# Decoder layer: three-branch latent attention, cross-attention and a routed expert block

A Trainium2 kernel in Tile, and a series of changes to it. Each change is traced through the code, then its result is given.

The layer handles eight sequences of 256 tokens: three-branch attention over four groups of four heads, then cross-attention, then eight experts weighted by a router. Each stage is a Python generator that yields operations, and `Machine.run` advances them together, issuing the operation with the earliest modelled start and using `rank` to choose among near-ties. Matmuls write the eight PSUM banks behind `mtile`; VectorE and ScalarE evacuate them, and GpSimd works beside them on SBUF tiles; DMAs from the SP queue load inputs and weights. SBUF tiles share slots by tag, with `m.release` returning a slot in the model, and `done` with `seen` makes one generator wait until another has issued its work. Semaphores between the issued instructions are derived from the tiles that they read and write.

## The inputs

The reference program's inputs, by name, type and shape:

~~~text
x: float32 [8, 256, 256]
ctx_1024: float32 [8, 256, 256]
mask_BxS2_bf1: bool [8, 256]
L0_attn_w_cq: float32 [256, 96]
L0_attn_g_qnorm: float32 [96]
L0_attn_w_dq_nope: float32 [96, 512]
L0_attn_w_dq_rope: float32 [96, 1024]
L0_attn_w_ckv: float32 [256, 32]
L0_attn_g_kvnorm: float32 [32]
L0_attn_w_dk_nope: float32 [32, 512]
L0_attn_w_dv: float32 [32, 512]
L0_attn_w_krope: float32 [256, 64]
L0_attn_w_imp: float32 [256, 1]
L0_attn_w_selk: float32 [256, 1536]
L0_attn_w_selv: float32 [256, 512]
L0_attn_w_wink: float32 [256, 1536]
L0_attn_w_winv: float32 [256, 512]
L0_attn_w_gate: float32 [256, 3]
L0_attn_w_proj: float32 [512, 256]
L0_xattn_Wq: float32 [256, 256]
L0_xattn_bq: float32 [256]
L0_xattn_Wk: float32 [256, 256]
L0_xattn_bk: float32 [256]
L0_xattn_Wv: float32 [256, 256]
L0_xattn_bv: float32 [256]
L0_xattn_Wo: float32 [256, 256]
L0_xattn_bo: float32 [256]
L0_ffn_W1: float32 [8, 256, 1024]
L0_ffn_b1: float32 [8, 1024]
L0_ffn_W2: float32 [8, 1024, 256]
L0_ffn_b2: float32 [8, 256]
L0_ffn_Wr: float32 [256, 8]
L0_ffn_br: float32 [8]
~~~

## The kernel

This version passes the check below. Parts that the changes do not touch are left out, as marked.

~~~python
import math
from contextlib import ExitStack
import concourse.bass as bass
import concourse.tile as tile
from concourse import mybir
from concourse.masks import make_causal_mask, make_identity
from concourse._compat import with_exitstack
F32 = mybir.dt.float32
U8 = mybir.dt.uint8
U32 = mybir.dt.uint32
AF = mybir.ActivationFunctionType
ALU = mybir.AluOpType
AX = mybir.AxisListType
PSUM = bass.MemoryType.PSUM
P = 128
B, T, C = 8, 256, 256
H = 16
ROPE, NOPE, DH, VH = 64, 32, 96, 32
QL, KVL = 96, 32
KEEP = 64
HG, NHG = 4, 4
KX = T + KEEP
N0 = P + KEEP
RMS_EPS = 1e-6
LN_EPS = 1e-5
XH = 16
FILL = 1e8
E, HID = 8, 1024
NHC = HID // P
NEG = -1e30
LOWEST = -3.4028234663852886e38
QSCALE = 1.0 / math.sqrt(DH)
AHEAD = 4
ENGINES = {
# ... lines 35 to 40 left out
def free_size(ap):
    return math.prod(ap.shape[1:])
# ... lines 43 to 58 left out
ON_CHIP = (bass.MemoryType.SB, PSUM)
class Issuer:
    def __init__(self, name, engine, cost):
        self.name, self.engine, self.cost = name, engine, cost
# ... lines 63 to 73 left out
def dve_us(kind, n, kw):
    return {"bn_stats": 0.43, "bn_aggr": 0.2, "reciprocal": 0.2 + 0.005 * n}.get(kind, 0.15 + 0.00106 * n)
def act_us(kind, n, kw):
    if kind == "copy":
        return 0.17 + 0.00083 * n
    return 0.29 + 0.0008 * n + (0.22 if kw.get("accum_out") is not None else 0.0)
def pool_us(kind, n, kw):
    if kind == "tensor_tensor":
        return 1.0 if n <= 4 else 0.2 + 0.00166 * n
    return 0.2 + (0.004 if kind == "tensor_scalar" else 0.0012) * n
class Machine:
# ... lines 85 to 92 left out
    def pool(self, pool, bufs):
        def tile_(shape, tag, name, dtype=F32):
# ... lines 95 to 97 left out
            t = pool.tile(shape, dtype, tag=tag, name=name, bufs=bufs)
# ... lines 99 to 101 left out
    def release(self, *tiles):
        for t in tiles:
            name = t.tensor.name
            self.slots[self.tag[name]].append(self.touched[name])
# ... lines 106 to 118 left out
    def take(self, name):
        slots = self.slots[self.pending.pop(name)]
        self.given[name] = min(slots)
        slots.remove(min(slots))
# ... lines 123 to 162 left out
    def thread(self, rank, gen):
        self.threads.append([rank, gen, None])
    def run(self):
        threads = self.threads
        def advance(th):
            th[2] = next(th[1], None)
            if th[2] is None:
                threads.remove(th)
        for th in list(threads):
            advance(th)
        while threads:
            best = {}
            moved = False
            self.reserved = {}
            for th in sorted(threads, key=lambda th: th[0]):
                item = th[2]
                if isinstance(item, int):
                    th[0] = item
                    advance(th)
                    moved = True
                    continue
                if callable(item):
                    if item():
                        advance(th)
                        moved = True
                    continue
                ops = item if isinstance(item, tuple) else (item,)
                op = min(ops, key=lambda o: self.start(o) + o.us)
                t = self.start(op)
                if t == math.inf:
                    continue
                rank = 0 if op.engine != "PE" and any(self.tag.get(n, "") == self.urgent for n, _ in op.reads) else th[0]
                best.setdefault(op.engine, []).append((t, rank, op, th))
            if moved:
                continue
            picks = []
            for found in best.values():
                first = min(t for t, *_ in found)
                picks.append(min((x for x in found if x[0] <= first + 0.1), key=lambda x: (x[1], x[0])))
            assert picks, "no thread can go on"
            t, _, op, th = min(picks, key=lambda x: x[0])
            self.commit(op, t)
            advance(th)
@with_exitstack
def decoder_layer(ctx: ExitStack, tc: tile.TileContext, a: dict, out: bass.AP):
# ... lines 208 to 210 left out
    V = Issuer("DVE", nc.vector, dve_us)
    A = Issuer("ACT", nc.scalar, act_us)
    G = Issuer("POOL", nc.gpsimd, pool_us)
    def dma(out, in_, queue="SP"):
        engine = {"SP": nc.sync, "ACT": nc.scalar}[queue]
        on_chip = out if out.space in ON_CHIP else in_
        outs = [out] if on_chip is out else []
        ins = [in_] if on_chip is in_ else []
        size = math.prod(on_chip.shape) * (1 if on_chip.dtype == U8 else 4)
        return Op(queue, 0.5, outs, ins, lambda: engine.dma_start(out=out, in_=in_), size=size)
    def mm(out, lhsT, rhs, start=True, stop=True, share=1):
        us = 2 * 0.00084 * max(free_size(rhs), free_size(lhsT)) / share
        return Op(
            "PE",
            us,
            [out],
            [lhsT, rhs],
            lambda: nc.tensor.matmul(out, lhsT, rhs, start=start, stop=stop, skip_group_check=share > 1),
            lag=0.17,
        )
    def tr(out, in_):
        n = in_.shape[0]
        return Op("PE", 0.11, [out], [in_], lambda: nc.tensor.transpose(out, in_, ident[:n, :n]), lag=0.17)
    def group(ops, extra=0.0):
        op = Op("PE", sum(o.us for o in ops) + extra, [], [], lambda: [o.issue() for o in ops], lag=0.17)
        op.writes = list(dict.fromkeys(k for o in ops for k in o.writes))
        op.reads = list(dict.fromkeys(k for o in ops for k in o.reads))
        return op
    def copied(dst, src):
        return V.tensor_copy(dst, src), A.copy(dst, src)
    const = ctx.enter_context(tc.tile_pool(name="const", bufs=1))
    sb = ctx.enter_context(tc.tile_pool(name="sb", bufs=1))
    ps = ctx.enter_context(tc.tile_pool(name="ps", bufs=1, space=PSUM))
    small = ctx.enter_context(tc.tile_pool(name="small", bufs=4))
    one, two, three, four, eight = (m.pool(sb, n) for n in (1, 2, 3, 4, 8))
    mtile_ = m.pool(ps, 8)
    m.urgent = (id(ps), "m")
    def mtile(shape, name):
        return mtile_(shape, "m", name)
    def fixed(name, shape, dtype=F32):
        return const.tile(shape, dtype, tag=name, name=name)
    def tiny(name, shape, dtype=F32, bufs=2):
        return small.tile(shape, dtype, tag=name, name=name, bufs=bufs)
    done = set()
    def seen(*key):
        return lambda: (key if len(key) > 1 else key[0]) in done
    ident = fixed("ident", [P, P])
    make_identity(nc, ident)
# ... lines 259 to 263 left out
    nc.vector.memset(nhalf, -0.5)
    iota = fixed("iota", [P, KEEP])
    nc.gpsimd.iota(
        iota, pattern=[[1, KEEP]], base=0, channel_multiplier=0, allow_small_or_imprecise_dtypes=True
    )
    for t in (ident, causal, nhalf, iota):
        for k in Op.blocks(t[:]):
            m.written[k] = ("", 0.0)
    def kp(x):
        return x.rearrange("(k p) c -> p k c", p=P)
# ... lines 274 to 276 left out
    tab = fixed("tab", [P, 2, T])
    wvs = fixed("wvs", [P, 2, H * VH])
    wvw = fixed("wvw", [P, 2, H * VH])
    wq = fixed("wq", [P, 1, NHG, 3, HG * 32])
    wkw = fixed("wkw", [P, 2, NHG, 3, HG * 32])
    wks = fixed("wks", [P, 2, NHG, 3, HG * 32])
    wkv = fixed("wkv", [64, 2, 2, P])
    gkv = fixed("gkv", [64, 1])
    wkr4 = fixed("wkr4", [P, 4, HG, 32])
    wo = fixed("wo", [P, 4, C])
    xWq = fixed("xWq", [P, 2, 512])
    xWk = fixed("xWk", [P, 2, 512])
    xWv = fixed("xWv", [P, 2, C])
    xb = fixed("xb", [P, 9])
    bv = fixed("bv", [P, 2])
    bo = fixed("bo", [P, C])
    wr = fixed("wr", [P, 2, E])
    br = fixed("br", [P, E])
    b1 = fixed("b1", [P, E * NHC])
    b2 = fixed("b2", [E, C])
    qb = fixed("qb", [P, 4])
    vs = fixed("vs", [P, 2, H * VH])
    vx = fixed("vx", [P, 2, H, 32])
    wos = fixed("wos", [P, 2, C])
    def setup():
        yield dma(wgi, kp(a["w_gi"]))
        yield from load_sequence(0)
        yield dma(wA, kp(a["w_lora"]))
        wkr = two([P, 2, ROPE], "turn", "wkr")
        yield dma(wkr, kp(a["w_krope"]))
        for j in range(HG):
            yield dma(tab[bass.ts(j, 32)], a["rope"][0:32, 1])
        done.add("tab")
        yield dma(gcol, a["g_norm"])
        for n in range(2):
            yield dma(gkv[bass.ts(n, 32)], a["g_norm"][QL:P])
        done.add("inputs")
        yield V.tensor_scalar(
            wkr4,
            wkr.rearrange("p k (i r) -> p (k i) r", r=32).unsqueeze(2).to_broadcast([P, 4, HG, 32]),
            1.0 / H,
            None,
            ALU.mult,
        )
        m.release(wkr)
        yield seen("staged", 0)
        up = a["w_up"][QL:P, 0 : 2 * H * VH].rearrange("r (v g n c) -> n v r g c", v=2, n=2, c=P)
        for n in range(2):
            for v in range(2):
                yield dma(wkv[bass.ts(n, 32), :, v], up[n, v])
        done.add("latent weights")
        yield dma(wvw, kp(a["w_winv"]))
        yield dma(wvs, kp(a["w_selv"]))
        done.add("setup")
    def zeros():
        yield G.memset(vs[KEEP:P, 0], 0.0)
        yield G.memset(vs[0:KEEP, 1], 0.0)
        yield seen("heads", 0, 0)
        yield G.memset(vx, 0.0)
        yield dma(wo, a["w_proj"].rearrange("(g p) c -> p g c", p=P))
        yield dma(xWk, kp(a["xWk"]))
        yield dma(xb, a["xb"])
        yield dma(xWv, kp(a["xWv"]))
        done.add("ctx weights")
        yield dma(xWq, kp(a["xWq"]))
        yield dma(bo, a["bo"].partition_broadcast(P))
        values = a["bv"].rearrange("(g i j d) -> j i d g", i=2, j=4, d=XH)
        rows = a["xWo"].rearrange("(g i j d) c -> j i d g c", i=2, j=4, d=XH)
        for j in range(4):
            for i in range(2):
                yield dma(wos[bass.ds(32 * j + XH * i, XH)], rows[j, i])
                yield dma(bv[bass.ds(32 * j + XH * i, XH)], values[j, i])
        yield V.tensor_scalar(qb, xb[:, 0:4], 0.25, None, ALU.mult)
        wide = two([P, 2, P], "turn", "wide")
        yield G.tensor_copy(wide, bv.unsqueeze(2).to_broadcast([P, 2, P]))
        pb = mtile([P, C], "pbo")
        yield group([mm(pb, wide[:, g], wos[:, g], g == 0, g == 1) for g in range(2)])
        m.release(wide)
        yield V.tensor_tensor(bo, pb, bo, ALU.add)
        m.release(pb)
        done.add("query weights")
        yield dma(wr, kp(a["Wr"]))
        yield dma(br, a["br"].partition_broadcast(P))
        yield dma(b1, a["b1"])
        yield dma(b2, a["b2"])
        done.add("router weights")
    def rearrange(g):
        todo = (
            (wq, a["w_up"][0:QL], QL, 1, lambda o, i: V.tensor_scalar(o, i, QSCALE, None, ALU.mult)),
            (wkw, a["w_wink"], P, 2, A.copy),
            (wks, a["w_selk"], P, 2, G.tensor_copy),
        )
        staged = []
        yield seen("staged", g - 1) if g else seen("inputs")
        if g:
            yield seen("setup")
        for w, src, rows, k, _ in todo:
            t = three([P, 2, HG * DH], ("w1", "w2")[g % 2], "stage")
            staged.append(t)
            yield dma(t[0:rows, 0:k], src[:, bass.ts(g, HG * DH)].rearrange("(k p) c -> p k c", p=rows))
        done.add(("staged", g))
        for t, (w, src, rows, k, copy) in zip(staged, todo):
            for i in range(k):
                yield copy(
                    w[0:rows, i, g].rearrange("p i (h r) -> p i h r", h=HG),
                    t[0:rows, i].rearrange("p (h i r) -> p i h r", i=3, r=32),
                )
            m.release(t)
        done.add(("parts", g))
    xTs, xrs, cTs, w1s, w2s = {}, {}, {}, {}, {}
    def load_sequence(s):
        xTs[s] = t = three([P, 2, T], "xT", "xT")
        yield dma(t, kp(a["xT"][:, bass.ts(s, T)]))
        xrs[s] = t = three([P, 2, C], "xr", "xr")
        yield dma(t, a["x"][bass.ts(s, T), :].rearrange("(t p) c -> p t c", p=P))
        done.add(("x", s))
    def load_x():
        yield seen("heads", 0, 1)
        for s in range(1, B):
            yield from load_sequence(s)
    def load_c():
        yield seen("heads", 0, 0)
        for s in range(B):
            if s:
                yield seen("normed", s - 1)
            t = one([P, 2, T], "oTx", "cT")
            yield dma(t, kp(a["ctxT"][:, bass.ts(s, T)]))
            cTs[s] = t
    def load_w(kept, tag, shape, source):
        yield seen("parts", NHG - 1)
        for n in range(B * E * 2):
            t = three(shape, tag, tag)
            yield dma(t, source(n // 2 % E, n % 2))
            kept[n] = t
    def rsqrt(dst, src, n):
        return G.tensor_tensor(dst, src, nhalf[:, :n], ALU.pow)
    def layernorm(xr):
        mv = tiny("mv", [P, 2, 2], bufs=3)
        rstd = tiny("rstd", [P, 2], bufs=3)
        for i in range(2):
            st = tiny("st", [P, 6], bufs=3)
            yield V.bn_stats(st, xr[:, i, :])
            yield V.bn_aggr(mv[:, i, :], st)
        var = tiny("var", [P, 2], bufs=3)
        yield V.tensor_scalar(var, mv[:, :, 1], LN_EPS, None, ALU.add)
        yield rsqrt(rstd, var, 2)
        for i in range(2):
            yield V.tensor_scalar(
                xr[:, i], xr[:, i], mv[:, i, 0:1], rstd[:, i : i + 1], ALU.subtract, ALU.mult
            )
    def transpose_rows(xT, xr):
        pt = mtile([P, 2, T], "ptx")
        yield group([tr(pt[:, k, bass.ts(i, P)], xr[:, i, bass.ts(k, P)]) for k in range(2) for i in range(2)])
        yield copied(xT, pt)
        m.release(pt)
    def turn(dst, src, n):
        yield seen("tab")
        full = two([P, 2, 2, T], "turn", "turn")
        t = full[:, :, :, 0:n]
        yield V.tensor_tensor(
            t,
            src.unsqueeze(2).to_broadcast([P, 2, 2, n]),
            tab[:, :, 0:n].unsqueeze(1).to_broadcast([P, 2, 2, n]),
            ALU.mult,
        )
        def like(d, x):
            return x if len(d.shape) == 2 else x.rearrange("p (c t) -> p c t", c=2)
        yield G.tensor_tensor(dst[0], like(dst[0], t[:, 0, 0]), like(dst[0], t[:, 1, 1]), ALU.subtract)
        yield G.tensor_tensor(dst[1], like(dst[1], t[:, 0, 1]), like(dst[1], t[:, 1, 0]), ALU.add)
        m.release(full)
    def window(k, i):
        first = k[:, i, 0:P]
        return bass.AP(first.tensor, first.offset, [first.ap[0], [N0, 2], first.ap[1]])
    def strided(t, lo, step, count, n):
        first = t[..., lo : lo + n]
        return bass.AP(first.tensor, first.offset, [*first.ap[:-1], [step, count], first.ap[-1]])
    def weigh(t, f):
        for _ in range(len(t.shape) - len(f.shape)):
            f = f.unsqueeze(len(f.shape))
        return G.tensor_tensor(t, t, f.to_broadcast(list(t.shape)), ALU.mult)
    pro = {}
    def selection(s, d):
        xT, xr = xTs[s], xrs[s]
        sc = one([1, T], "sc", "sc")
        yield m.claim(sc)
        pi = mtile([1, T], "pi")
        yield group([mm(pi, wgi[:, k, 3:4], xT[:, k, :], k == 0, k == 1) for k in range(2)])
        yield copied(sc, pi)
        m.release(pi)
        left = one([1, T], "left", "left")
        for i in range(KEEP // 8):
            m8 = tiny("m8", [1, 8])
            src = left if i else sc
            yield V.max(m8, src)
            yield V.match_replace(left, m8, src, LOWEST)
        yield V.tensor_tensor(left, left, sc, ALU.not_equal)
        yield V.tensor_tensor_scan(sc, left, left, 0.0, ALU.add, ALU.max)
# ... lines 474 to 481 left out
        m.release(pp)
        hot = one([P, 2, KEEP], "left", "hot")
        for i in range(2):
            yield G.tensor_scalar(hot[:, i, :], iota, pos[:, i : i + 1], None, ALU.is_equal)
        selT = one([P, 2, 2, KEEP], "selT", "selT")
        yield m.claim(selT)
        pg = mtile([P, 2, KEEP], "psel")
        yield group(
            [
                mm(pg[:, k, :], xr[:, i, bass.ts(k, P)], hot[:, i, :], i == 0, i == 1)
                for k in range(2)
                for i in range(2)
            ]
        )
        m.release(hot)
        yield V.tensor_copy(selT, pg.unsqueeze(2).to_broadcast([P, 2, 2, KEEP]))
        m.release(pg)
        d["selT"] = selT
        done.add(("selected", s))
        if s:
            yield seen("products", s - 1, NHG - 1)
        pv = mtile([P, H * VH], "pvs")
        yield group(
            [mm(pv, selT[:, k].rearrange("p i s -> p (i s)"), wvs[:, k, :], k == 0, k == 1) for k in range(2)]
        )
        for i in range(2):
            yield copied(vs[bass.ts(i, KEEP), i], pv[bass.ts(i, KEEP)])
        m.release(pv)
        done.add(("selected values", s))
    def latents(s, d):
        xT = xTs[s]
        lat = two([P, 2, P], "turn", "lat")
        yield m.claim(lat)
        pl = mtile([P, 2, P], "pl")
        yield group([mm(pl[:, i, :], xT[:, k, bass.ts(i, P)], wA[:, k, :], k == 0, k == 1) for i in range(2) for k in range(2)])
        yield copied(lat, pl)
        m.release(pl)
        sq = two([P, 2, P], "turn", "sq")
        yield G.tensor_tensor(sq, lat, lat, ALU.mult)
        ms = tiny("ms", [P, 2, 2])
        rs = tiny("rs", [P, 2, 2])
        parts = ((0, QL), (QL, P))
        for w, (lo, hi) in enumerate(parts):
            yield V.tensor_reduce(ms[:, w, :], sq[:, :, lo:hi], AX.X, ALU.add)
        m.release(sq)
        for w, (lo, hi) in enumerate(parts):
            yield V.tensor_scalar(ms[:, w, :], ms[:, w, :], 1.0 / (hi - lo), RMS_EPS, ALU.mult, ALU.add)
        yield rsqrt(rs.rearrange("p a b -> p (a b)"), ms.rearrange("p a b -> p (a b)"), 4)
        lT = one([P, T], "lT", "lT")
        lk = one([64, T], "lk", "lk")
        yield m.claim(lT, lk)
        yield seen("inputs")
        twice = two([P, 2, 2, 32], "turn", "twice")
        yield V.tensor_tensor(
            lat[:, :, 0:QL], lat[:, :, 0:QL], rs[:, 0, :].unsqueeze(2).to_broadcast([P, 2, QL]), ALU.mult
        )
        yield V.tensor_tensor(
            twice,
            lat[:, :, QL:P].unsqueeze(2).to_broadcast([P, 2, 2, 32]),
            rs[:, 1, :].unsqueeze(2).unsqueeze(3).to_broadcast([P, 2, 2, 32]),
            ALU.mult,
        )
        plt = mtile([P, 2, T], "plt")
        yield group([tr(plt[0:QL, 0, bass.ts(i, P)], lat[:, i, 0:QL]) for i in range(2)])
        yield group([tr(plt[0:64, 1, bass.ts(i, P)], twice[:, i].rearrange("p n c -> p (n c)")) for i in range(2)])
        m.release(lat, twice)
        yield V.tensor_scalar(lT[0:QL], plt[0:QL, 0], gcol[0:QL], None, ALU.mult)
        yield V.tensor_scalar(lk, plt[0:64, 1], gkv, None, ALU.mult)
        m.release(plt)
        d["lT"], d["lk"] = lT, lk
        done.add(("latent", s))
        lx = one([P, 2, T], "lx", "lx")
        yield m.claim(lx)
        pk = mtile([P, 2, T], "pkr")
        for i in range(2):
            yield group(
                [
                    mm(pk[:, i], wkr4[:, 2 * k + i].rearrange("p h r -> p (h r)"), xT[:, k, :], k == 0, k == 1)
                    for k in range(2)
                ]
            )
        yield from turn([lx[:, 0], lx[:, 1]], pk, T)
        m.release(pk)
        d["lx"] = lx
        done.add(("shared", s))
    def gates(s, d):
        xs = tiny("xs", [P, 2])
        yield V.tensor_reduce(xs, xTs[s], AX.X, ALU.add)
        xw = one([P, 2, P], "sc", "xw")
        yield G.tensor_copy(xw, xs.unsqueeze(2).to_broadcast([P, 2, P]))
        pg = mtile([P, 3], "pg")
# ... lines 573 to 583 left out
        done.add(("gate", s))
    def each(rank, make):
        def gen():
            for s in range(B):
                yield rank + AHEAD * s
                yield seen("x", s)
                yield from make(s, pro.setdefault(s, {}))
        m.thread(rank, gen())
    heads = {}
    def project():
        for s in range(B):
            yield 2 + AHEAD * s
            d = pro.setdefault(s, {})
            for g in range(NHG):
                yield seen("latent", s)
                yield seen("parts", g)
                yield seen("latent weights")
                xT = xTs[s]
                h = {}
                for name, shape in (("q", [P, 3, T]), ("kx", [P, 3, KX]), ("vw", [P, 2, P])):
                    h[name] = two(shape, name, name)
                yield m.claim(h["q"], h["kx"])
                lT = d["lT"]
                pq = mtile([P, 2, T], "pq")
                yield group([mm(pq[:, i], wq[0:QL, 0, g, i], lT[0:QL, :]) for i in range(2)])
                yield from turn([h["q"][:, 0], h["q"][:, 1]], pq, T)
                m.release(pq)
                pk = mtile([P, 2, T], "pk")
                for i in range(2):
                    yield group([mm(pk[:, i], wkw[:, k, g, i], xT[:, k, :], k == 0, k == 1) for k in range(2)])
                yield from turn([window(h["kx"], 0), window(h["kx"], 1)], pk, T)
                m.release(pk)
                pq = mtile([P, T], "pqn")
                yield mm(pq, wq[0:QL, 0, g, 2], lT[0:QL, :])
                yield copied(h["q"][:, 2], pq)
                m.release(pq)
                pk = mtile([P, T], "pkm")
                yield group([mm(pk, wkw[:, k, g, 2], xT[:, k, :], k == 0, k == 1) for k in range(2)])
                yield copied(window(h["kx"], 2), pk.rearrange("p (c t) -> p c t", c=2))
                m.release(pk)
                yield seen("selected", s)
                ks = mtile([P, 3, KEEP], "pks")
                yield group(
                    [
                        mm(ks[:, i], wks[:, k, g, i], d["selT"][:, k, 0], k == 0, k == 1)
                        for i in range(3)
                        for k in range(2)
                    ]
                )
                yield from turn([h["kx"][:, i, P:N0] for i in range(2)], ks[:, 0:2], KEEP)
                yield copied(h["kx"][:, 2, P:N0], ks[:, 2])
                m.release(ks)
                heads[s, g] = h
                done.add(("heads", s, g))
                yield m.claim(h["vw"])
                pv = mtile([P, 2, P], "pv")
                yield group(
                    [
                        mm(pv[:, i], xT[:, k, bass.ts(i, P)], wvw[:, k, bass.ts(g, P)], k == 0, k == 1)
                        for i in range(2)
                        for k in range(2)
                    ]
                )
                yield copied(h["vw"], pv)
                m.release(pv)
                if g == NHG - 1:
                    m.release(d["lT"], d["selT"])
                done.add(("values", s, g))
    def latent_pairs(name):
        for s in range(B):
            yield 2 + AHEAD * s
            d = pro.setdefault(s, {})
            for g in range(2):
                yield seen("heads", s, 2 * g)
                lk = d["lk"]
                t = one([P, 2, T], name, name)
                d[name, g] = t
                ps = [mtile([P, T], "p" + name) for _ in range(2)]
                yield m.claim(t)
                yield m.claim(*ps)
                ops = []
                for n, p_ in enumerate(ps):
                    rows = bass.ts(n, 32)
                    if name == "kn":
                        ops.append((p_, wkv[rows, g, 0], lk[rows]))
                    else:
                        ops += [(p_[:, bass.ts(i, P)], lk[rows, bass.ts(i, P)], wkv[rows, g, 1]) for i in range(2)]
                if name != "kn":
                    ops = ops[0::2] + ops[1::2]
                yield group([mm(*op, share=2) for op in ops], 0.1)
                for n, p_ in enumerate(ps):
                    yield copied(t[:, n], p_)
                m.release(*ps)
                done.add((name, s, g))
                if name != "kn" and g == 1:
                    yield seen("kn", s, 1)
                    m.release(lk)
# ... lines 681 to 695 left out
    def first():
        for s in range(B):
            yield 2 + AHEAD * s
            d = pro.setdefault(s, {})
            for g in range(NHG):
                yield seen("heads", s, g)
                h = heads[s, g]
                for which, name in enumerate(("pr", "pl")):
# ... lines 704 to 719 left out
                    for j in range(HG):
                        yield V.tensor_tensor(t[:, j, 0:3], strided(st[j], 0, P if which else N0, 3, P), causal, ALU.add)
                        if not which:
                            yield copied(t[:, j, 3].rearrange("p (q k) -> p q k", q=2), strided(st[j], P, N0, 2, KEEP))
                        m.release(st[j])
                    h[name] = t
                    done.add((name, s, g))
    def weighing(name):
        for s in range(B):
            yield 2 + AHEAD * s
            for g in range(NHG):
# ... lines 731 to 738 left out
                if name == "pr":
                    of_sel = nm[:, 2:4].rearrange("p q h -> p h q")
                    yield V.tensor_reduce(of_sel, sel, AX.X, ALU.max, negate=True)
                    of_sel = of_sel.unsqueeze(3).to_broadcast([P, HG, 2, KEEP])
                    yield V.tensor_tensor(sel, sel, of_sel, ALU.add), G.tensor_tensor(sel, sel, of_sel, ALU.add)
                    yield A.activation(sel, sel, AF.Exp)
                    yield V.tensor_reduce(w[:, 2:4].rearrange("p q h -> p h q"), sel, AX.X, ALU.add)
                for j in range(HG):
                    for n, low in enumerate(lows):
                        yield A.activation(
                            low[:, j],
                            low[:, j],
                            AF.Exp,
                            bias=nm[:, n, j : j + 1],
                            accum_out=w[:, n, j : j + 1],
                        )
                n = 4 if name == "pr" else 2
                yield V.reciprocal(w[:, 0:n], w[:, 0:n])
                yield seen("gate", s)
                gate = pro[s]["gate"]
                for n, k in ((0, 2), (2, 1)) if name == "pr" else ((0, 0),):
                    yield G.tensor_scalar(w[:, n : n + 2], w[:, n : n + 2], gate[:, k : k + 1], None, ALU.mult)
                for n, low in enumerate(lows):
                    yield weigh(low, w[:, n])
                if name == "pr":
                    yield weigh(sel, w[:, 2:4].rearrange("p q h -> p h q"))
                done.add(("weighed", name, s, g))
    lock = []
    def turned(h, name, srcs):
        n = len(srcs)
        t = one([P, HG, n, P], "pt", name)
        yield m.claim(t)
        for j in range(HG):
            pt = mtile([P, n, P], "pt")
            yield group([tr(pt[:, c, :], x[:, j]) for c, x in enumerate(srcs)])
            yield copied(t[:, j], pt)
            m.release(pt)
        h[name] = t
    def products():
        for s in range(B):
            yield 3 + AHEAD * s
            oT = None
            for g in range(NHG):
                yield seen("weighed", "pr", s, g)
                yield seen("weighed", "pl", s, g)
                yield seen("selected values", s)
                yield seen("values", s, g)
                yield seen("vl", s, g // 2)
                vl = pro[s]["vl", g // 2][:, g % 2].rearrange("p (i c) -> p i c", i=2)
                if g == 0:
                    oT = one([P, NHG, T], "oT", "oT")
                    yield m.claim(oT)
                yield lambda: not lock
                lock.append(1)
                h = heads[s, g]
                yield from turned(h, "pa", [h["pr"][:, :, c] for c in range(4)])
                m.release(h["pr"])
                o = mtile([P, T], "o")
                def times(blocks, first, last):
                    ops = []
                    for n, (lo, hi, v, src, c) in enumerate(blocks):
                        for j in reversed(range(HG)):
                            ops.append(
                                mm(
                                    o[bass.ts(j, 32), lo:hi],
                                    v(j),
                                    src[:, j, c : c + (hi - lo) // P].rearrange("p c t -> p (c t)"),
                                    first and n == 0,
                                    last and n == len(blocks) - 1,
                                    share=4,
                                )
                            )
                    return group(ops, 0.3)
                yield times(
                    (
                        (0, T, lambda j: h["vw"][:, 0, bass.ts(j, VH)], h["pa"], 0),
                        (P, T, lambda j: h["vw"][:, 1, bass.ts(j, VH)], h["pa"], 2),
                        (0, P, lambda j: vs[:, 0, bass.ts(HG * g + j, VH)], h["pa"], 3),
                        (P, T, lambda j: vs[:, 1, bass.ts(HG * g + j, VH)], h["pa"], 3),
                    ),
                    True,
                    False,
                )
                m.release(h["pa"])
                yield from turned(h, "pb", [h["pl"][:, :, c] for c in (2, 0, 1)])
                m.release(h["pl"])
                yield times(
                    (
                        (P, T, lambda j: vl[:, 1, bass.ts(j, VH)], h["pb"], 0),
                        (0, T, lambda j: vl[:, 0, bass.ts(j, VH)], h["pb"], 1),
                    ),
                    False,
                    True,
                )
                m.release(h["pb"], h["vw"])
                if g % 2:
                    m.release(pro[s]["vl", g // 2])
                yield copied(oT[:, g, :], o)
                m.release(o)
                lock.pop()
                done.add(("products", s, g))
            pro[s]["oT"] = oT
    def projected(s, oT, w):
        xr = xrs[s]
        for i in range(2):
            py = mtile([P, C], "pyo")
            n = w.shape[1]
            yield group([mm(py, oT[:, g, bass.ts(i, P)], w[:, g, :], g == 0, g == n - 1) for g in range(n)])
            yield V.tensor_tensor(xr[:, i, :], py, xr[:, i, :], ALU.add)
            m.release(py)
        m.release(oT)
    def between():
        for s in range(B):
            yield 1 + AHEAD * s
            yield seen("products", s, NHG - 1)
            yield lambda: "oT" in pro[s]
            yield from projected(s, pro[s]["oT"], wo)
            yield from layernorm(xrs[s])
            yield from transpose_rows(xTs[s], xrs[s])
            done.add(("middle", s))
    xa = {}
    def context():
        for s in range(B):
            yield 4 + AHEAD * s
            yield lambda: "ctx weights" in done and s in cTs
            d = xa.setdefault(s, {})
            cT = cTs[s]
            kx = one([P, 4, T], "xkx", "xkx")
            yield m.claim(kx)
            k8 = one([P, T], "keep8", "keep8", U8)
            yield dma(k8, a["mask"][s].partition_broadcast(P))
            keep = one([P, T], "left", "keep")
            yield V.tensor_scalar(keep, k8, xb[:, 8:9], None, ALU.subtract)
            m.release(k8)
            for g0 in (0, 2):
                pk = mtile([P, 2, T], "xpk")
                for i in range(2):
                    yield group([mm(pk[:, i], xWk[:, k, bass.ts(g0 + i, P)], cT[:, k, :], k == 0, k == 1) for k in range(2)])
                for i in range(2):
                    g = g0 + i
                    yield V.scalar_tensor_tensor(kx[:, g, :], pk[:, i], xb[:, 4 + g : 5 + g], keep, ALU.add, ALU.mult)
                m.release(pk)
            m.release(keep)
            d["kx"] = kx
            if s:
                yield seen("x products", s - 1, NHG - 1)
            pv = mtile([P, 2, C], "xpv")
            for i in range(2):
                yield group([mm(pv[:, i], cT[:, k, bass.ts(i, P)], xWv[:, k, :], k == 0, k == 1) for k in range(2)])
            m.release(cT)
            for i in range(2):
                for n in range(2):
                    yield copied(
                        vx[:, i].rearrange("p (g n j) d -> p g n j d", n=2, j=HG)[:, :, n, :, bass.ts(n, XH)],
                        pv[:, i].rearrange("p (g n j d) -> p g n j d", n=2, j=HG, d=XH)[:, :, n],
                    )
            m.release(pv)
            done.add(("context", s))
    def second():
# ... lines 898 to 966 left out
    def x_products():
        for s in range(B):
            yield 3 + AHEAD * s
            for g in range(0, NHG, 2):
# ... lines 971 to 978 left out
                for n in range(2):
# ... lines 980 to 1005 left out
                    m.release(xt)
                yield copied(oT[:, g // 2, :], o)
                m.release(o)
                lock.pop()
                done.add(("x products", s, g + 1))
            xa[s]["oT"] = oT
            done.add(("x out", s))
    routed = {}
    def after():
        for s in range(B):
# ... lines 1016 to 1018 left out
            yield from projected(s, xa[s]["oT"], wos)
            xT, xr = xTs[s], xrs[s]
            yield from layernorm(xr)
            yield from transpose_rows(xT, xr)
            done.add(("normed", s))
            yield seen("router weights")
            plg = mtile([P, 2, E], "plg")
            yield group([mm(plg[:, i, :], xT[:, k, bass.ts(i, P)], wr[:, k, :], k == 0, k == 1) for i in range(2) for k in range(2)])
            lg = tiny("lg", [P, 2, E])
            yield V.tensor_tensor(lg, plg, br.unsqueeze(1).to_broadcast([P, 2, E]), ALU.add)
# ... lines 1029 to 1052 left out
            yield V.reciprocal(rsum, rsum)
            rw = tiny("rw", [P, 2, E], bufs=4)
            yield V.tensor_tensor(rw, lg, rsum.unsqueeze(2).to_broadcast([P, 2, E]), ALU.mult)
            rT = one([E, 2, P], "sc", "rT")
            yield m.claim(rT)
            prt = mtile([E, 2, P], "prt")
            yield group([tr(prt[:, i, :], rw[:, i, :]) for i in range(2)])
            yield copied(rT, prt)
            m.release(prt)
            pb = mtile([P, 2, C], "pb")
            yield group([mm(pb[:, i], rT[:, i, :], b2) for i in range(2)])
            m.release(rT)
            for i in range(2):
                yield V.tensor_tensor(xr[:, i, :], pb[:, i], xr[:, i, :], ALU.add)
            m.release(pb)
            routed[s] = rw
            done.add(("routed", s))
    def experts():
        for s in range(B):
            yield seen("normed", s)
            xT, xr = xTs[s], xrs[s]
            for e in range(E):
                n0 = (s * E + e) * 2
                hT = []
                for c in range(NHC):
                    n = n0 + c // 4
                    yield lambda: n in w1s
                    ph = mtile([P, T], "ph")
                    yield group([mm(ph, w1s[n][:, k, bass.ts(c % 4, P)], xT[:, k, :], k == 0, k == 1) for k in range(2)])
                    h = eight([P, T], "h", "h")
                    bias = b1[:, e * NHC + c : e * NHC + c + 1]
                    yield (
                        V.tensor_scalar(h, ph, bias, 0.0, ALU.add, ALU.max),
                        A.activation(h, ph, AF.Relu, bias=bias),
                    )
                    m.release(ph)
                    hT.append(h)
                    if c % 4 == 3:
                        m.release(w1s[n])
                for i in range(2):
                    py = mtile([P, C], "py")
                    for half in range(2):
                        n = n0 + half
                        yield lambda: n in w2s
                        yield group(
                            [
                                mm(py, hT[c][:, bass.ts(i, P)], w2s[n][:, c % 4, :], c == 0, c == NHC - 1)
                                for c in range(4 * half, 4 * half + 4)
                            ]
                        )
                        if i == 1:
                            m.release(w2s[n], *hT[4 * half : 4 * half + 4])
                    yield seen("routed", s)
                    rw = routed[s]
                    yield V.scalar_tensor_tensor(xr[:, i, :], py, rw[:, i, e : e + 1], xr[:, i, :], ALU.mult, ALU.add)
                    m.release(py)
            m.release(xT)
            yield from layernorm(xr)
            yield dma(out[bass.ts(s, T), :].rearrange("(t p) c -> p t c", p=P), xr)
            m.release(xr)
    m.thread(0, setup())
    m.thread(0, load_x())
    for g in range(NHG):
        m.thread(1 + g, rearrange(g))
    m.thread(5, zeros())
    m.thread(5, load_c())
    m.thread(6, load_w(w1s, "w1", [P, 2, HID // 2], lambda e, half: kp(a["W1"][e][:, bass.ts(half, HID // 2)])))
    m.thread(
        6,
        load_w(
            w2s,
            "w2",
            [P, NHC // 2, C],
            lambda e, half: a["W2"][e][bass.ts(half, HID // 2)].rearrange("(c p) d -> p c d", p=P),
        ),
    )
    m.thread(1, second())
    m.thread(2, first())
    m.thread(2, weighing("pr"))
    m.thread(2, weighing("pl"))
    m.thread(2, x_weighing())
    m.thread(2, x_products())
    m.thread(3, products())
    m.thread(2, between())
    m.thread(2, after())
    m.thread(4, project())
    m.thread(2, latent_pairs("kn"))
    m.thread(3, latent_pairs("vl"))
    each(3, latents)
    each(5, selection)
    each(7, gates)
    m.thread(5, context())
    m.thread(99, experts())
    m.run()
def _packed(inputs):
    import numpy as np
    g = {k: np.asarray(v) for k, v in inputs.items()}
    at = {k[len("L0_attn_") :]: v for k, v in g.items() if k.startswith("L0_attn_")}
    xa = {k[len("L0_xattn_") :]: v for k, v in g.items() if k.startswith("L0_xattn_")}
    ff = {k[len("L0_ffn_") :]: v for k, v in g.items() if k.startswith("L0_ffn_")}
    f32 = np.float32
    x = g["x"].reshape(B * T, C)
    ctx = g["ctx_1024"].reshape(B * T, C)
    w_up = np.zeros((P, H * DH), f32)
    w_up[:QL] = np.concatenate(
        [at["w_dq_rope"].reshape(QL, H, ROPE), at["w_dq_nope"].reshape(QL, H, NOPE)], axis=2
    ).reshape(QL, H * DH)
    w_up[QL:, :512] = at["w_dk_nope"]
    w_up[QL:, 512:1024] = at["w_dv"]
    def turned_first(w):
        w = w.reshape(C, H, DH)
        return np.concatenate([w[:, :, NOPE:], w[:, :, :NOPE]], axis=2).reshape(C, H * DH)
# ... lines 1165 to 1179 left out
    packed = {
        "x": x,
        "xT": x.T,
        "ctxT": ctx.T,
        "mask": g["mask_BxS2_bf1"].view(np.uint8),
# ... lines 1185 to 1210 left out
def kernel(**inputs):
# ... lines 1212 to 1217 left out
    for name, a in _packed(inputs).items():
        arrays[f"in_{name}"] = a
        args[name] = nc.dram_tensor(
            f"in_{name}", a.shape, _mybir.dt.from_np(a.dtype), kind="ExternalInput"
        ).ap()
    out = nc.dram_tensor("out", (B * T, C), F32, kind="ExternalOutput").ap()
# ... lines 1224 to 1228 left out
~~~

## The check

Each version is built for the chip and then run in the instruction-level simulator with its race detector on. The run must end, and the outputs must be finite and agree with the reference within bounds. A version can fail by a data race (a PSUM bank conflict among them), a semaphore race, a deadlock, NaN or inf, wrong values, a read of memory that it has not written, or a refusal by the build. The simulator fills memory that was never written with NaN and refuses most reads of bytes that still belong to an earlier tile. Tile gives a tile its slot at its first write; tiles of one tag take their slots in the order in which the code first writes them, while other ready work may be reordered; a deadlock over slots is found when the kernel is built.

## Change 1, to the kernel above

~~~diff
--- before.py
+++ after.py
@@ -1069,8 +1069,8 @@
             done.add(("routed", s))
     def experts():
         for s in range(B):
-            yield seen("normed", s)
-            xT, xr = xTs[s], xrs[s]
+            yield seen("routed", s)
+            xT, xr, rw = xTs[s], xrs[s], routed[s]
             for e in range(E):
                 n0 = (s * E + e) * 2
                 hT = []
@@ -1102,8 +1102,6 @@
                         )
                         if i == 1:
                             m.release(w2s[n], *hT[4 * half : 4 * half + 4])
-                    yield seen("routed", s)
-                    rw = routed[s]
                     yield V.scalar_tensor_tensor(xr[:, i, :], py, rw[:, i, e : e + 1], xr[:, i, :], ALU.mult, ALU.add)
                     m.release(py)
             m.release(xT)
@@ -1138,9 +1136,9 @@
     m.thread(4, project())
     m.thread(2, latent_pairs("kn"))
     m.thread(3, latent_pairs("vl"))
-    each(3, latents)
+    each(5, latents)
     each(5, selection)
-    each(7, gates)
+    each(5, gates)
     m.thread(5, context())
     m.thread(99, experts())
     m.run()
~~~

The change makes `experts` wait for `routed` before a sequence's first expert matmul, fetches `rw` there, and starts `latents` and `gates` at rank 5. Two things are to be checked: whether `after` can reach `routed` for every sequence without a slot that only `experts` releases, and whether the tiles of the shared tags `sc`, `left` and `turn` are first written in an order their releases can serve.

For sequence s, `after` sets `routed[s] = rw` and then adds `("routed", s)`, so the lookup at the head of `experts` finds its entry. At that wait `experts` holds no PSUM bank and no `h` slot for s. The slots it alone gives back are `xT` and `xr` (three each), `h` and, once `rearrange` is done, `w1` and `w2`; `rw` has four buffers, last read by the expert add. `after(s)` therefore needs experts of s-3 and s-4, whose explicit waits are for `routed` of those sequences and for weights that `load_w` loads into slots that earlier experts give back. The chain steps down and ends at sequences 0 to 2, which need no earlier expert.

`sc` has one slot for `sc`, `xw` and `rT`; `left` has one for `left`, `hot` and `keep`; `turn` has two. `run` skips an operation whose start is `math.inf`, and rank chooses among the others. `rT` keeps `sc` across banks `prt` and `pb`, and `keep` keeps `left` across `xpk`. `selection` takes `sc` before `left`, and no printed holder of `left` asks for `sc`. `hot` holds `left` until `project` releases `selT`, and `project` asks for neither `sc` nor `left`. While `lat` waits for `lT` and `lk` it leaves the second `turn` slot to `full`, so releases serve every first write.

Verdict: it passes the check.

Result: the version passed the check.

## Change 2, to the kernel above

~~~diff
--- before.py
+++ after.py
@@ -295,7 +295,7 @@
     b1 = fixed("b1", [P, E * NHC])
     b2 = fixed("b2", [E, C])
     qb = fixed("qb", [P, 4])
-    vs = fixed("vs", [P, 2, H * VH])
+    vs = fixed("vs", [P, H * VH])
     vx = fixed("vx", [P, 2, H, 32])
     wos = fixed("wos", [P, 2, C])
     def setup():
@@ -329,8 +329,6 @@
         yield dma(wvs, kp(a["w_selv"]))
         done.add("setup")
     def zeros():
-        yield G.memset(vs[KEEP:P, 0], 0.0)
-        yield G.memset(vs[0:KEEP, 1], 0.0)
         yield seen("heads", 0, 0)
         yield G.memset(vx, 0.0)
         yield dma(wo, a["w_proj"].rearrange("(g p) c -> p g c", p=P))
@@ -397,9 +395,7 @@
     def load_c():
         yield seen("heads", 0, 0)
         for s in range(B):
-            if s:
-                yield seen("normed", s - 1)
-            t = one([P, 2, T], "oTx", "cT")
+            t = one([P, 2, T], "cT", "cT")
             yield dma(t, kp(a["ctxT"][:, bass.ts(s, T)]))
             cTs[s] = t
     def load_w(kept, tag, shape, source):
@@ -504,8 +500,7 @@
         yield group(
             [mm(pv, selT[:, k].rearrange("p i s -> p (i s)"), wvs[:, k, :], k == 0, k == 1) for k in range(2)]
         )
-        for i in range(2):
-            yield copied(vs[bass.ts(i, KEEP), i], pv[bass.ts(i, KEEP)])
+        yield copied(vs, pv)
         m.release(pv)
         done.add(("selected values", s))
     def latents(s, d):
@@ -798,11 +793,14 @@
                     ops = []
                     for n, (lo, hi, v, src, c) in enumerate(blocks):
                         for j in reversed(range(HG)):
+                            values = v(j)
+                            rows = values.shape[0]
+                            low = lo // P * KEEP if rows < P else 0
                             ops.append(
                                 mm(
                                     o[bass.ts(j, 32), lo:hi],
-                                    v(j),
-                                    src[:, j, c : c + (hi - lo) // P].rearrange("p c t -> p (c t)"),
+                                    values,
+                                    src[low : low + rows, j, c : c + (hi - lo) // P].rearrange("p c t -> p (c t)"),
                                     first and n == 0,
                                     last and n == len(blocks) - 1,
                                     share=4,
@@ -813,8 +811,8 @@
                     (
                         (0, T, lambda j: h["vw"][:, 0, bass.ts(j, VH)], h["pa"], 0),
                         (P, T, lambda j: h["vw"][:, 1, bass.ts(j, VH)], h["pa"], 2),
-                        (0, P, lambda j: vs[:, 0, bass.ts(HG * g + j, VH)], h["pa"], 3),
-                        (P, T, lambda j: vs[:, 1, bass.ts(HG * g + j, VH)], h["pa"], 3),
+                        (0, P, lambda j: vs[0:KEEP, bass.ts(HG * g + j, VH)], h["pa"], 3),
+                        (P, T, lambda j: vs[KEEP:P, bass.ts(HG * g + j, VH)], h["pa"], 3),
                     ),
                     True,
                     False,
@@ -1138,9 +1136,9 @@
     m.thread(4, project())
     m.thread(2, latent_pairs("kn"))
     m.thread(3, latent_pairs("vl"))
-    each(3, latents)
+    each(5, latents)
     each(5, selection)
-    each(7, gates)
+    each(5, gates)
     m.thread(5, context())
     m.thread(99, experts())
     m.run()
~~~

The change stores `vs` without its zeroed halves, multiplies it by 64-row slices, gives `cT` its own tag without the `normed` wait, and alters two thread ranks. Two things are to be checked: whether `low` and `rows` pair each half of `vs` with the matching partitions of `h["pa"]`, and whether `context`, free to run earlier, takes its `left` and `cT` slots without a circular wait.

`selT` holds the 64 chosen columns twice, so `pv` carries the selected values on partitions 0-63 and again on 64-127, and `copied(vs, pv)` writes all 128. Plane 3 of `h["pa"]` has query block 0's weights on partitions 0-63 and block 1's on 64-127. Block `(0, P, ...)` gets `rows` 64 and `low` 0; block `(P, T, ...)` gets `low` 64. The halves pair correctly.

These operands form two row tiles, one starting at partition 0 and one at 64. `o` is 256 fp32 columns inside one bank. `group` issues `n` = 2 for `j` = 3, 2, 1, 0 and then `n` = 3, `j` = 3, with no wait between. Both `j` = 3 matmuls write partitions 96-127 of that bank. The Trainium skill's PSUM page says that writes from different row tiles of one tiling mode into one bank and quadrant collide, and it guards PSUM by bank and quadrant rather than by address, so this is an unordered write on a chip too.

`context` releases `keep` before `seen("x products", s - 1, NHG - 1)`, and among the printed lines only `load_c` asks for the `cT` slot, so no circle closes there.

Verdict: it fails with a data race.

Result: the version failed with a data race.

~~~text
PsumBankConflict: PSUM bank conflict (core 0): PE WRITE(o_754) and the earlier PE WRITE(o_754) both use PSUM bank 7, partitions 96-127, and nothing orders them: the earlier instruction is PE instruction #224 and engine PE is only synchronized with PE instructions through #215. PSUM collision: two Tensor Engine matmuls from different row tiles (stationary operands at SBUF partitions 0 and 64, tiling mode 64x32) write the same PSUM bank quadrant (partitions 96-127 and 96-127) without ordering. The PE array runs different row tiles of one tiling mode concurrently; on trn2 this is NRT error 1004 (PSUM_COLLISION) at 4 or more fp32 columns per matmul and silently wrong sums at 1-2 columns. Order the two with a semaphore wait, or put them on different banks. (neuron-cc's scheduler fences such pairs, in a pass concourse does not run; Tile serializes the accesses to each PSUM bank.)
[cut]
~~~

## Change 3, to the kernel above

~~~diff
--- before.py
+++ after.py
@@ -1138,9 +1138,9 @@
     m.thread(4, project())
     m.thread(2, latent_pairs("kn"))
     m.thread(3, latent_pairs("vl"))
-    each(3, latents)
+    each(5, latents)
     each(5, selection)
-    each(7, gates)
+    each(5, gates)
     m.thread(5, context())
     m.thread(99, experts())
     m.run()
~~~

The change starts the `latents` thread at rank 5 instead of 3 and the `gates` thread at rank 5 instead of 7. Two things are to be checked: whether tiles of the shared tags `sc`, `left` and `turn` are still first written in an order their releases can serve, and whether every read of `lT`, `lk` and `gate` still follows its write under the new issue order.

`take` removes an entry from a tag's list and `release` appends one; `run` passes over an operation whose start is `math.inf`, and rank orders operations that can start. `selection` claims `sc` before it writes `left`, while, of these tags, `xw` and `rT` hold `sc` only and `keep` holds `left` only. No printed line asks for `sc` while holding `left`. `hot` waits for `selT`, which `project` releases at `g == NHG - 1`; `project` asks for neither `sc` nor `left`, and `selection` has given `sc` back by then, since no line from `hot` on releases it. Of the two `turn` slots, `latents` keeps only `lat` while it claims `lT` and `lk`: `sq` is already released and `twice` is not yet written. The other slot serves `full`, freed after two POOL operations. The holds do not close a circle.

`run` calls `self.commit(op, t)` before it advances the generator that yielded the operation, so `("latent", s)` is added after both `V.tensor_scalar` writes of `lT` and `lk` are issued. `project` waits for it and, of the two, reads only `lT[0:QL]`; `latent_pairs` waits for `heads`, which follows. `weighing` waits for `seen("gate", s)` before `pro[s]["gate"]`. These waits name keys, not ranks, so every read follows its write.

Verdict: it passes the check.

Result: the version passed the check.
